# A change to a kernel

A Trainium2 kernel in raw Bass. Each change is traced through the code before it is run; then its result is given, and at the end why.

## The inputs

The reference program's inputs, by name, type and shape:

~~~text
x: float32 [6250, 256]
src: int32 [100000]
dst: int32 [100000]
edge_attr_64: float32 [100000, 64]
L0_gnn_W1: float32 [64, 256]
L0_gnn_b1: float32 [256]
L0_gnn_W2: float32 [256, 256]
L0_gnn_b2: float32 [256]
L0_gnn_U1: float32 [512, 256]
L0_gnn_c1: float32 [256]
L0_gnn_U2: float32 [256, 256]
L0_gnn_c2: float32 [256]
L0_ffn_gate_w: float32 [256, 8]
L0_ffn_gate_b: float32 [8]
L0_ffn_W1: float32 [8, 256, 512]
L0_ffn_b1: float32 [8, 512]
L0_ffn_W2: float32 [8, 512, 256]
L0_ffn_b2: float32 [8, 256]
~~~

## The kernel

This version passes the check below. Parts that the changes do not touch are left out, as marked.

~~~python
import concourse.bass as bass
import numpy as np
from concourse import mybir
from contextlib import ExitStack
F32 = mybir.dt.float32
F32R = mybir.dt.float32r
F16 = mybir.dt.float16
I32 = mybir.dt.int32
ALU = mybir.AluOpType
ACT = mybir.ActivationFunctionType
AX = mybir.AxisListType
P = 128
N_NODES = 6250
N_EDGES = 100000
D = 256
DC = D // P
NRBF = 64
NT = -(-N_NODES // P)
NPAD = NT * P
SUP = 512
ST = SUP // P
NS = -(-N_EDGES // SUP)
EPAD = NS * SUP
HALF_S = NS // 2
WIN = 64
PACK = 1 << 13
AW = NPAD + WIN
GT = 7
NG = NT // GT
GN = GT * P
GH = GN // 2
NE = 8
H = 512
HC = H // P
XB = 512
XT = XB // P
# ... lines 37 to 43 stand in the diff
MSG_SCALE = 2 * H_SCALE
class Alloc:
    def __init__(self, nc, ctx, stage):
        self.nc, self.ctx, self.stage = nc, ctx, stage
    def sb(self, name, shape, dt=F32):
        return self.ctx.enter_context(self.nc.sbuf_tensor(f"{self.stage}_{name}", shape, dt))
    def ps(self, name, shape):
        return self.ctx.enter_context(self.nc.psum_tensor(f"{self.stage}_{name}", shape, F32))
    def sem(self, name):
        return self.ctx.enter_context(self.nc.semaphore(f"{self.stage}_{name}"))
def inverse_root(dve, chain, r, root, v):
    chain(dve.reciprocal(r, root))
    chain(dve.tensor_tensor(root, r, r, ALU.mult))
    chain(dve.tensor_tensor(root, root, v, ALU.mult))
    chain(dve.tensor_scalar(root, root, -0.5, 1.5, ALU.mult, ALU.add))
    chain(dve.tensor_tensor(r, r, root, ALU.mult))
def normalise(nc, x, scaled_h, dst_rows, seg_scratch, seg_table):
    with ExitStack() as ctx:
        a = Alloc(nc, ctx, "norm")
        xin = [a.sb(f"x{i}", [P, GT, D]) for i in range(2)]
# ... lines 64 to 69 left out
        rows = a.sb("dst_rows", [HALF_S, 2, SUP], I32)
        rows_f = a.sb("dst_rows_f", [HALF_S, 2, SUP])
        span = a.sb("span", [HALF_S, 2, 2])
        span_i = a.sb("span_i", [HALF_S, 2, 2], I32)
        flat = a.sb("flat", [1, NS, 2], I32)
        flat_f = a.sb("flat_f", [1, NS])
        zeros = a.sb("zeros", [1, NS])
        upto = a.sb("upto", [1, NS])
        table = a.sb("table", [1, NS, 4], I32)
# ... lines 79 to 81 left out
        rows_in = a.sem("rows_in")
# ... lines 83 to 87 left out
        step = a.sem("vector_step")
# ... lines 89 to 94 left out
        def _(sp):
            sp.dma_start(rows[:], dst_rows).then_inc(rows_in, 16)
            for g in range(NG):
# ... lines 98 to 101 left out
        def _(act):
# ... lines 103 to 106 left out
            for g in range(NG):
# ... lines 108 to 111 left out
                if g == 1:
                    act.wait_ge(table_ready, 1)
                    act.dma_start(seg_table, table[:]).then_inc(table_out, 16)
            act.wait_ge(table_out, 16)
            act.wait_ge(h_out[0], 16 * ((NG + 1) // 2))
            act.wait_ge(h_out[1], 16 * (NG // 2))
        @block.vector
        def _(dve):
            n = [0]
            def link(ins):
                n[0] += 1
                ins.then_inc(step, 1)
                dve.wait_ge(step, n[0])
            def spans():
                dve.wait_ge(rows_in, 16)
# ... lines 127 to 133 left out
            def window_table():
# ... lines 135 to 144 left out
                nc.vector.tensor_copy(table[:, :, 2], upto[:]).then_inc(table_ready, 1)
            spans()
            for g in range(NG):
# ... lines 148 to 156 left out
                nc.vector.tensor_scalar(var[:], mv[:, :, 1], EPS, H_SCALE ** -2, ALU.add, ALU.mult).then_inc(var_ready, 1)
# ... lines 158 to 168 left out
def entry(eng, table, row, column):
    most = (PACK * (NPAD // WIN + 1), NPAD - 1, NS * (NPAD // WIN))[column]
    return eng.value_load(table[0:1, bass.ds(row, 1), column:column + 1].rearrange("o s c -> o (s c)"),
                          min_val=0, max_val=most)
def edges(nc, aggr, rbf, src_cols, dst_cols, scaled_h, seg_table, w1, b1, w2, b2):
    with ExitStack() as ctx:
        a = Alloc(nc, ctx, "edge")
        w1f = a.sb("w1f", [P, D])
        w1hi, w1lo = a.sb("w1hi", [P, D], F32R), a.sb("w1lo", [P, D], F32R)
        w2f = a.sb("w2f", [P, DC, D])
        w2hi, w2lo = a.sb("w2hi", [P, DC, D], F32R), a.sb("w2lo", [P, DC, D], F32R)
        b1c = a.sb("b1c", [P, DC])
# ... lines 181 to 188 left out
        node = a.sb("node", [P, AW])
        table = a.sb("table", [1, NS, 4], I32)
# ... lines 191 to 202 left out
        p1 = a.ps("p1", [P, DC, SUP])
        p2 = [a.ps(f"p2_{i}", [P, ST, D]) for i in range(2)]
        pg = [a.ps(f"pg{i}", [P, DC, 256]) for i in range(2)]
        consts_in = a.sem("consts_in")
# ... lines 207 to 211 left out
        l1_done = a.sem("l1_done")
# ... lines 213 to 215 left out
        l2_done = a.sem("l2_done")
        tanh_done = a.sem("tanh_done")
        rows_in = [a.sem(f"rows_in{i}") for i in range(4)]
# ... lines 219 to 229 left out
        xhi_done = a.sem("xhi_done")
# ... lines 231 to 234 left out
        def _(sp):
            sp.dma_start(src[:], src_cols).then_inc(src_in, 16)
            sp.dma_start(w1f[0:NRBF, :], w1).then_inc(consts_in, 16)
            sp.dma_start(w1f[NRBF:P, :], w1).then_inc(consts_in, 16)
            sp.dma_start(w2f[:], w2.rearrange("(c p) n -> p c n", p=P)).then_inc(consts_in, 16)
            sp.dma_start(b1c[:], b1).then_inc(consts_in, 16)
            sp.dma_start(b2f[0:1, :], b2).then_inc(consts_in, 16)
            sp.dma_start(b2f[32:33, :], b2).then_inc(consts_in, 16)
            sp.dma_start(dst[:], dst_cols).then_inc(consts_in, 16)
            sp.dma_start(table[:], seg_table).then_inc(consts_in, 16)
            sp.dma_start(starts[:], seg_table[0].partition_broadcast(P)).then_inc(consts_in, 16)
            def load(q, u, first):
                if not first:
                    sp.wait_ge(x_split, 2 * q - 2)
                cols = bass.ds(q * (2 * SUP), 2 * SUP)
                sp.dma_start(xr[u][0:NRBF, :], rbf[:, cols]).then_inc(x_in[u], 16)
                sp.dma_start(xr[u][NRBF:P, :], rbf[:, cols]).then_inc(x_in[u], 16)
# ... lines 252 to 257 left out
        def _(pool):
# ... lines 259 to 263 left out
            def gather(k, u, first):
                if not first:
                    pool.wait_ge(msg_done, k - 3)
                nc.gpsimd.tensor_copy(idx[u][:], src[:, bass.ds(k * ST, ST)]).then_inc(idx_copied, 1)
                pool.wait_ge(idx_copied, k + 1)
                pool.sem_inc(idx_seen, 1)
                for t in range(ST):
# ... lines 271 to 273 left out
                    ).then_inc(rows_in[u], 16)
# ... lines 275 to 280 left out
        def _(act):
            act.wait_ge(consts_in, 16 * NCONST)
            def silu(k, u, first):
                act.wait_ge(l1_done, k + 1)
# ... lines 285 to 289 left out
            def round_hi(k, u, first):
                act.wait_ge(silu_done, k + 1)
                if not first:
                    act.wait_ge(l2_done, k - 1)
                nc.scalar.activation(hhi[u][:], hid[u][:], ACT.Copy).then_inc(hi_done, 1)
            def tanh(k, u, first):
                act.wait_ge(l2_done, k + 1)
                if not first:
                    act.wait_ge(mlo_done, k - 1)
                nc.scalar.activation(msg[u][:], p2[u][:], ACT.Tanh, scale=0.5).then_inc(tanh_done, 1)
            def round_msg(k, u, first):
# ... lines 301 to 303 left out
                nc.scalar.activation(mhi[u][:], msg[u % 2][:], ACT.Copy).then_inc(mhi_done, 1)
            def round_x(k, u, first, loaded):
                act.wait_ge(x_in[(u // 2) % 2], loaded)
                if not first:
                    act.wait_ge(l1_done, k - 1)
                part = xr[(u // 2) % 2][:, (u % 2) * SUP:(u % 2 + 1) * SUP]
                nc.scalar.activation(xs[u % 2][:], part, ACT.Copy).then_inc(xhi_done, 1)
            def step(k, u, start, loaded):
# ... lines 312 to 331 left out
        def _(dve):
            n = [0]
            def chain(ins):
                n[0] += 1
                ins.then_inc(prep, 1)
                dve.wait_ge(prep, n[0])
            dve.wait_ge(consts_in, 16 * NCONST)
# ... lines 339 to 353 left out
            def split_x(k, u):
                dve.wait_ge(xhi_done, k + 1)
                part = xr[(u // 2) % 2][:, (u % 2) * SUP:(u % 2 + 1) * SUP]
                nc.vector.tensor_tensor(xs[u % 2][NRBF:P, :], part[NRBF:P, :], xs[u % 2][NRBF:P, :].bitcast(F32),
                                        ALU.subtract).then_inc(x_split, 1)
            def lo(k, u, first):
                dve.wait_ge(hi_done, k + 1)
                if not first:
                    dve.wait_ge(l2_done, k - 1)
                nc.vector.tensor_tensor(hlo[u % 2][:], hid[u % 2][:], hhi[u % 2][:].bitcast(F32),
                                        ALU.subtract).then_inc(lo_done, 1)
            def message(k, u, filled):
                dve.wait_ge(tanh_done, k + 1)
                dve.wait_ge(rows_in[u], filled)
                nc.vector.scalar_tensor_tensor(out=msg[u % 2][:], in0=msg[u % 2][:], scalar=1.0,
                                               in1=ghs[u][:].rearrange("p t d -> p (t d)"),
                                               op0=ALU.add, op1=ALU.mult).then_inc(msg_done, 1)
            def low_msg(k, u, first):
# ... lines 372 to 374 left out
                nc.vector.tensor_tensor(mlo[u][:], msg[u % 2][:], mhi[u][:], ALU.subtract).then_inc(mlo_done, 1)
# ... lines 376 to 383 left out
            def add(k, u, first, word):
                w0 = nc.s_assert_within(word - word // PACK * PACK, 0, NPAD - 1,
                                        skip_runtime_bounds_check_because="it is a node")
# ... lines 387 to 389 left out
                part = aggr[:, :, bass.ds(w0, WIN)]
                nc.vector.tensor_tensor(part, part, pg[u % 2][:, :, 0:WIN], ALU.add).then_inc(sum_added, 1)
                extra(k, u, word)
            def extra(k, u, word):
                with dve.If(word >= PACK):
                    w0 = entry(dve, table, k, 1)
                    before = entry(dve, table, k, 2)
                    with dve.Fori(0, word // PACK) as j:
                        dve.wait_ge(sum_added, k + 1)
                        offset = nc.s_assert_within(
                            j * WIN + WIN, 0, NPAD - 1,
                            skip_runtime_bounds_check_because="it is at most the span of the nodes")
                        start = nc.s_assert_within(
                            w0 + j * WIN + WIN, 0, NPAD - 1,
                            skip_runtime_bounds_check_because="it is at most the superblock's last node")
                        compare(ohx[:], k, offset).then_inc(extra_onehot, 1)
                        dve.wait_ge(extra_sum, before + j + 1)
                        part = aggr[:, :, bass.ds(start, WIN)]
                        nc.vector.tensor_tensor(part, part, pg[u % 2][:, :, 0:WIN], ALU.add)\
                            .then_inc(extra_added, 1)
                        dve.wait_ge(extra_added, before + j + 1)
            def step(k, u, start, filled, ahead=True):
# ... lines 412 to 418 left out
                if start >= 4:
                    word = entry(dve, table, k - 4, 0)
# ... lines 421 to 444 left out
        def _(pe):
            pe.wait_ge(weights_split, 1)
            pe.wait_ge(consts_in, 16 * NCONST)
            mm = nc.tensor.matmul
            def layer1(k, u, first):
# ... lines 450 to 456 left out
                last.then_inc(l1_done, 1)
            def layer2(k, u, first):
# ... lines 459 to 461 left out
                for t in range(ST):
                    out = p2[u % 2][:, t, :]
                    mm(out, one[:], b2parts[:], start=True, stop=False)
                    for c in range(DC):
                        hi = hhi[u % 2][:, c, t * P:(t + 1) * P]
                        lo = hlo[u % 2][:, c, t * P:(t + 1) * P]
# ... lines 468 to 470 left out
                last.then_inc(l2_done, 1)
            def segment(k, u, one_hot):
                for c in range(DC):
                    for t in range(ST):
                        part = slice(t * D + c * P, t * D + (c + 1) * P)
# ... lines 476 to 485 left out
            def extra(k, u, word):
                with pe.If(word >= PACK):
                    before = entry(pe, table, k, 2)
                    with pe.Fori(0, word // PACK) as j:
                        pe.wait_ge(extra_onehot, before + j + 1)
                        segment(k, u, ohx).then_inc(extra_sum, 1)
                    pe.wait_ge(extra_added, before + word // PACK)
            def step(k, u, start):
# ... lines 494 to 496 left out
                if start >= 4:
                    word = entry(pe, table, k - 4, 0)
# ... lines 499 to 512 left out
def nodes(nc, aggr, route, x, scaled_h, x1_rows, lists, results, u1, c1, u2, c2, gate_w, gate_b):
    slot_a, slot_b, weight_a, weight_b, fill, _, _ = route
    with ExitStack() as ctx:
        a = Alloc(nc, ctx, "node")
        BF = mybir.dt.bfloat16
        zeros = a.sb("zeros", [P, 1, D])
# ... lines 519 to 524 left out
        ident = a.sb("ident", [P, P])
# ... lines 526 to 555 left out
        pt = a.ps("pt", [P, 2, 512])
# ... lines 557 to 562 left out
        consts_in = a.sem("consts_in")
# ... lines 564 to 568 left out
        turned = a.sem("turned")
# ... lines 570 to 594 left out
        def rows(ap, g):
            return ap[bass.ds(g * GN, GN), :].rearrange("(t p) d -> p t d", p=P)
        @block.sync
        def _(sp):
            sp.dma_start(u1f[:], u1.rearrange("(c p) n -> p c n", p=P)).then_inc(consts_in, 16)
            sp.dma_start(u2f[:], u2.rearrange("(c p) n -> p c n", p=P)).then_inc(consts_in, 16)
            sp.dma_start(gw[:], gate_w.rearrange("(c p) n -> p c n", p=P)).then_inc(consts_in, 16)
            sp.dma_start(c1c[:], c1).then_inc(consts_in, 16)
            sp.dma_start(c2r[:], c2.partition_broadcast(P)).then_inc(consts_in, 16)
            sp.dma_start(gb[:], gate_b.partition_broadcast(P)).then_inc(consts_in, 16)
            def load(g, u, early):
                if not early:
                    sp.wait_ge(x1_done, g - 1)
                sp.dma_start(xg[u][:], rows(x, g)).then_inc(x_in[u], 16)
                sp.dma_start(hg[u][:], rows(scaled_h, g)).then_inc(x_in[u], 16)
            def clear(g):
                out = results[bass.ds(g * (CLEAR * P), CLEAR * P), :].rearrange("(t p) d -> p t d", p=P)
                sp.dma_start(out, zeros[:].broadcast_to([P, CLEAR, D])).then_inc(cleared, 16)
            def store(g, u):
                clear(g)
                sp.wait_ge(x1_done, g + 1)
                sp.dma_start(rows(x1_rows, g), x1[u][:]).then_inc(x1_out[u], 16)
# ... lines 617 to 627 left out
            sp.wait_ge(cleared, 16 * NG)
            sp.wait_ge(x1_out[0], 16 * ((NG + 1) // 2))
            sp.wait_ge(x1_out[1], 16 * (NG // 2))
        @block.gpsimd
        def _(pool):
            nc.gpsimd.memset(ident[:], 0.0).then_inc(mask_zero, 1)
# ... lines 634 to 636 left out
            nc.gpsimd.memset(zeros[:], 0.0).then_inc(masks, 1)
# ... lines 638 to 644 left out
            def scatter(g, u):
                pool.wait_ge(slots_done, g + 1)
                pool.sem_inc(slots_seen, 1)
# ... lines 648 to 656 left out
            pool.wait_ge(f_sent[0], 16 * 2 * GT * ((NG + 1) // 2))
            pool.wait_ge(f_sent[1], 16 * 2 * GT * (NG // 2))
# ... lines 659 to 665 left out
        def _(act):
            act.wait_ge(consts_in, 16 * NCONST)
            def copy(n, out):
                act.wait_ge(turned, n + 1)
# ... lines 670 to 678 left out
            def step(k, u):
# ... lines 680 to 704 left out
        def _(pe):
            mm = nc.tensor.matmul
            pe.wait_ge(consts_in, 16 * NCONST)
            pe.wait_ge(masks, 5)
            pe.wait_ge(prep, 1)
            def turn(n, tiles, c):
# ... lines 711 to 715 left out
                last.then_inc(turned, 1)
# ... lines 717 to 754 left out
            def step(k, u, next_loaded):
# ... lines 756 to 799 left out
        def _(dve):
            dve.wait_ge(consts_in, 16 * NCONST)
            nc.vector.tensor_scalar(u1f[:, 0:DC, :], u1f[:, 0:DC, :], 1 / H_SCALE, None, ALU.mult)
            nc.vector.tensor_scalar(u1f[:, DC:, :], u1f[:, DC:, :], 1 / MSG_SCALE, None, ALU.mult).then_inc(prep, 1)
# ... lines 804 to 808 left out
            def linker(sem, g, per_group):
                n = [0]
                def link(ins):
                    n[0] += 1
                    assert n[0] <= per_group
                    ins.then_inc(sem, 1)
                    dve.wait_ge(sem, g * per_group + n[0])
                return link
            def base(g, u, loaded):
                link = linker(base_links, g, 2)
                dve.wait_ge(x_in[u], loaded)
                if not isinstance(g, int) or g >= 2:
                    dve.wait_ge(x1_out[u], (g // 2) * 16 if isinstance(g, int) else (loaded - 32) // 2)
                    dve.wait_ge(f_sent[u], (g // 2) * (32 * GT) if isinstance(g, int) else (loaded - 32) * GT)
# ... lines 823 to 832 left out
            def norm(g, u):
# ... lines 834 to 838 left out
                dve.sem_inc(stats_seen, 1)
# ... lines 840 to 855 left out
            def shift(g):
# ... lines 857 to 861 left out
                nc.vector.tensor_tensor(logit[:], logit[:], top[:].unsqueeze(2).broadcast_to([P, GT, NE]),
                                        ALU.subtract).then_inc(shift_done, 1)
            def router(g):
# ... lines 865 to 871 left out
                other = prob[:].unsqueeze(2).broadcast_to(wide)
                own = prob[:].unsqueeze(3).broadcast_to(wide)
                nc.vector.tensor_tensor(beats[:], other, own, ALU.is_gt)
                link(nc.vector.tensor_tensor(ties[:], other, own, ALU.is_equal))
                link(nc.vector.tensor_tensor(ties[:], ties[:], lower[:].unsqueeze(1).broadcast_to(wide), ALU.mult))
                link(nc.vector.tensor_tensor(beats[:], beats[:], ties[:], ALU.add))
                link(nc.vector.tensor_reduce(rank[:], beats[:], AX.X, ALU.add))
# ... lines 879 to 881 left out
                tiles = bass.ds(g * GT, GT)
                link(nc.vector.tensor_tensor(pick[:], first[:], prob[:], ALU.mult))
                nc.vector.tensor_reduce(weight_a[:, tiles], pick[:], AX.X, ALU.add)
                link(nc.vector.tensor_tensor(rank[:], second[:], prob[:], ALU.mult))
                nc.vector.tensor_reduce(weight_b[:, tiles], rank[:], AX.X, ALU.add)
            def route(g, u):
                link = linker(route_links, g, 3)
                dve.wait_ge(place_done, g + 1)
                link(nc.vector.tensor_tensor(place[:], pplace.rearrange("p (t e) -> p t e", e=NE),
                                             fill[:].unsqueeze(1).broadcast_to([P, GT, NE]), ALU.add))
                nc.vector.tensor_tensor(fill[:], fill[:], ptotal, ALU.add)
                nc.vector.tensor_tensor(first[:], first[:], place[:], ALU.mult)
                link(nc.vector.tensor_tensor(second[:], second[:], place[:], ALU.mult))
                nc.vector.tensor_reduce(slot_f[:, 0, :], first[:], AX.X, ALU.add)
                link(nc.vector.tensor_reduce(slot_f[:, 1, :], second[:], AX.X, ALU.add))
                tiles = bass.ds(g * GT, GT)
                nc.vector.tensor_copy(slot_a[:, tiles], slot_f[:, 0, :])
                nc.vector.tensor_copy(slot_b[:, tiles], slot_f[:, 1, :])
# ... lines 900 to 902 left out
            def step(k, u, next_loaded):
                fixed = isinstance(k, int)
                if not fixed or k >= 1:
                    shift(k - 1)
                if not fixed or k < NG:
                    update(k, u)
                if not fixed or k >= 1:
                    router(k - 1)
                if not fixed or k < NG:
                    norm(k, u)
                if not fixed or k >= 1:
                    route(k - 1, 1 - u)
                if not fixed or k < NG - 1:
                    base(k + 1, 1 - u, next_loaded)
            base(0, 0, 32)
            step(0, 0, 32)
            step(1, 1, 64)
            with dve.Fori(1, LOOPS) as i:
                for u in range(2):
                    step(i * 2 + u, u, i * 32 + (32 if u == 0 else 64))
            for k in range(NG - 1, NG + 1):
                step(k, k % 2, None)
def experts(nc, route, lists, results, w1, b1, w2, b2):
    slot_a, slot_b, _, _, fill, index_a, index_b = route
    with ExitStack() as ctx:
        a = Alloc(nc, ctx, "exp")
        count = a.sb("count", [P, NE])
# ... lines 930 to 964 stand in the diff
        xhi_done = a.sem("xhi_done")
        xlo_done = a.sem("xlo_done")
        l1_done = a.sem("l1_done")
        gelu_done = a.sem("gelu_done")
# ... lines 969 to 1019 stand in the diff
            nc.gpsimd.memset(ident[:], 0.0).then_inc(ident_done, 1)
# ... lines 1021 to 1058 stand in the diff
            def chain(ins):
                n[0] += 1
                ins.then_inc(prep, 1)
                dve.wait_ge(prep, n[0])
# ... lines 1063 to 1142 stand in the diff
                        mm(p1[:, j, :], hi, xhi[:, c, :], start=c == 0, stop=False)
                        mm(p1[:, j, :], hi, xlo[:, c, :], start=False, stop=False)
# ... lines 1145 to 1165 stand in the diff
        a = Alloc(nc, ctx, "comb")
        x1 = [a.sb(f"x1_{i}", [P, GT, D]) for i in range(2)]
        ya = [a.sb(f"ya{i}", [P, GT, D]) for i in range(2)]
        yb = [a.sb(f"yb{i}", [P, GT, D]) for i in range(2)]
        x1_in = [a.sem(f"x1_in{i}") for i in range(2)]
        y_in = [a.sem(f"y_in{i}") for i in range(2)]
        half_done = a.sem("half_done")
        sum_done = a.sem("sum_done")
        sent = [a.sem(f"sent{i}") for i in range(2)]
        block = ctx.enter_context(nc.Block())
        x_v = x1_rows.rearrange("(g t p) d -> g p t d", p=P, t=GT)
        o_v = out.rearrange("(g t p) d -> g p t d", p=P, t=GT)
        @block.sync
        def _(sp):
            for g in range(NG):
                if g >= 2:
                    sp.wait_ge(sent[g % 2], 16 * (g // 2))
                sp.dma_start(x1[g % 2][:], x_v[g]).then_inc(x1_in[g % 2], 16)
        @block.gpsimd
        def _(pool):
            for g in range(NG):
                if g >= 2:
                    pool.wait_ge(sum_done, g - 1)
                for t in range(GT):
                    for slot, y in ((index_a, ya), (index_b, yb)):
                        nc.gpsimd.indirect_dma_start(
                            out=y[g % 2][:, t, :], out_offset=None, in_=results,
                            in_offset=bass.IndirectOffsetOnAxis(ap=slot[:, g * GT + t:g * GT + t + 1], axis=0),
                        ).then_inc(y_in[g % 2], 16)
        @block.vector
        def _(dve):
            for g in range(NG):
                dve.wait_ge(x1_in[g % 2], 16 * (g // 2 + 1))
                dve.wait_ge(y_in[g % 2], 16 * 2 * GT * (g // 2 + 1))
                for step, (weight, y) in enumerate(((weight_a, ya), (weight_b, yb))):
                    for t in range(GT):
                        tile = g * GT + t
                        last = nc.vector.scalar_tensor_tensor(
                            out=x1[g % 2][:, t, :], in0=y[g % 2][:, t, :], scalar=weight[:, tile:tile + 1],
                            in1=x1[g % 2][:, t, :], op0=ALU.mult, op1=ALU.add)
                    if step == 0:
# ... lines 1207 to 1210 left out
        def _(act):
            for g in range(NG):
                act.wait_ge(sum_done, g + 1)
                act.dma_start(o_v[g], x1[g % 2][:]).then_inc(sent[g % 2], 16)
            act.wait_ge(sent[0], 16 * ((NG + 1) // 2))
            act.wait_ge(sent[1], 16 * (NG // 2))
def build(nc, x, src_cols, dst_cols, dst_rows, rbf, w1, b1, w2, b2, u1, c1, u2, c2,
          gate_w, gate_b, ew1, eb1, ew2, eb2, out):
    scaled_h = nc.dram_tensor("scaled_h", (NPAD, D), F32, kind="Internal").ap()
    seg_scratch = nc.dram_tensor("seg_scratch", (NS, 2), I32, kind="Internal").ap()
    seg_table = nc.dram_tensor("seg_table", (1, NS, 4), I32, kind="Internal").ap()
    x1_rows = nc.dram_tensor("x1_rows", (NPAD, D), F32, kind="Internal").ap()
    lists = nc.dram_tensor("lists", (NE * LIST, D), F32, kind="Internal").ap()
    results = nc.dram_tensor("results", (RES, D), F32, kind="Internal").ap()
    with ExitStack() as ctx:
        a = Alloc(nc, ctx, "all")
        route = (a.sb("slot_a", [P, NT]), a.sb("slot_b", [P, NT]),
                 a.sb("weight_a", [P, NT]), a.sb("weight_b", [P, NT]), a.sb("fill", [P, NE]),
                 a.sb("index_a", [P, NT], I32), a.sb("index_b", [P, NT], I32))
        with ExitStack() as inner:
            aggr = inner.enter_context(nc.sbuf_tensor("aggr", [P, DC, AW], F32))
            normalise(nc, x, scaled_h, dst_rows, seg_scratch, seg_table)
            edges(nc, aggr, rbf, src_cols, dst_cols, scaled_h, seg_table, w1, b1, w2, b2)
            nodes(nc, aggr, route, x, scaled_h, x1_rows, lists, results, u1, c1, u2, c2, gate_w, gate_b)
        experts(nc, route, lists, results, ew1, eb1, ew2, eb2)
        combine(nc, route, x1_rows, results, out)
def kernel(**inputs):
# ... lines 1238 to 1240 left out
    def padded(a, rows, value=0):
        return np.concatenate([a, np.full((rows - a.shape[0], *a.shape[1:]), value, a.dtype)])
    src = padded(v["src"], EPAD)
    dst = padded(v["dst"], EPAD, NPAD - 1)
    arrays = {
        "x": padded(v["x"], NPAD),
        "src_cols": src.reshape(NS * ST, P).T,
        "dst_cols": dst.reshape(NS * ST, P).T,
        "dst_rows": dst.reshape(2, HALF_S, SUP).transpose(1, 0, 2),
        "rbf": padded(v["edge_attr_64"], EPAD).T,
        "w1": v["L0_gnn_W1"],
        "b1": v["L0_gnn_b1"].reshape(DC, P).T,
        "w2": v["L0_gnn_W2"],
        "b2": v["L0_gnn_b2"].reshape(1, D),
        "u1": v["L0_gnn_U1"],
        "c1": v["L0_gnn_c1"].reshape(DC, P).T,
        "u2": v["L0_gnn_U2"],
        "c2": v["L0_gnn_c2"],
        "gate_w": v["L0_ffn_gate_w"],
        "gate_b": v["L0_ffn_gate_b"],
# ... lines 1261 to 1267 stand in the diff
    for name, a in arrays.items():
        feeds[f"in_{name}"] = np.ascontiguousarray(a)
        args.append(nc.dram_tensor(f"in_{name}", a.shape, mybir.dt.from_np(a.dtype), kind="ExternalInput").ap())
    out = nc.dram_tensor("out", (NPAD, D), F32, kind="ExternalOutput").ap()
    build(nc, *args, out)
    result = run_bass_kernel_spmd(nc, [feeds], core_ids=[0])
    return result.results[0]["out"][:N_NODES]
~~~

## The check

Each version is built for the chip and then run in the instruction-level simulator with its race detector on. The run must end, and the outputs must be finite and agree with the reference within bounds. A version can fail by a data race, a semaphore race, a deadlock, NaN or inf, wrong values, a read of memory that it has not written, or a refusal by the build. The simulator fills memory that was never written with NaN and refuses most reads of bytes that still belong to an earlier tile. The race detector takes semaphore waits and drains, with what follows from them, as order. Queue order serves between TensorE's matmuls and transposes, except in the row-tile case below; on another engine it does not order a compute instruction's write after an earlier compute instruction's read, whatever the distance. It also counts as data races, when nothing orders them, two engines on one PSUM bank and 32-partition quadrant, reads included; two matmuls from different row tiles of one tiling mode into one bank and quadrant; and two Pool instructions in which different Q7 cores both read or both write the same 16 partitions, the cores being counted from each operand's start partition. A wait on an engine's compute instruction covers its earlier compute instructions. Most reads of SBUF or PSUM bytes last written under another tensor's name are refused, padding included.

## Change 1, to the kernel above

~~~diff
--- before.py
+++ after.py
@@ -37,7 +37,9 @@
 LIST = NPAD + XB
 MOST = -(-NPAD // XB)
 ALL = 2 * NPAD // XB + NE
-CLEAR = -(-ALL * XB // (NG * P))
+LISTED = 1 << MOST.bit_length()
+WHY = "ALL blocks hold two rows per node however they are routed"
+CLEAR = -(-(ALL + 1) * XB // (NG * P))
 RES = CLEAR * NG * P
 EPS = 1e-5
 H_SCALE = 512.0
@@ -930,35 +932,40 @@
         count_i = a.sb("count_i", [P, NE], I32)
         blocks_i = a.sb("blocks_i", [P, NE], I32)
         blocks_f = a.sb("blocks_f", [P, NE])
+        packed = a.sb("packed", [P, NE])
         upto = a.sb("upto", [P, NE])
         nought = a.sb("nought", [P, NE])
         shift = a.sb("shift", [P, NE])
-        moved = [a.sb(f"moved{i}", [P, NT]) for i in range(2)]
-        table = a.sb("table", [P, NE, 4], I32)
+        moved = [[a.sb(f"moved{c}{i}", [P, NT]) for i in range(2)] for c in "ab"]
+        table = a.sb("table", [P, NE, 2], I32)
         zeros = a.sb("zeros", [P, XT, D])
         ident = a.sb("ident", [P, P])
-        w1f = a.sb("w1f", [P, DC, H])
-        w2f = a.sb("w2f", [P, HC, D])
+        w1f = [a.sb(f"w1f{i}", [P, DC, H]) for i in range(2)]
+        w2f = [a.sb(f"w2f{i}", [P, HC, D]) for i in range(2)]
         w1hi = [a.sb(f"w1hi{i}", [P, DC, H], F32R) for i in range(2)]
         w1lo = [a.sb(f"w1lo{i}", [P, DC, H], F32R) for i in range(2)]
         w2hi = [a.sb(f"w2hi{i}", [P, HC, D], F32R) for i in range(2)]
         w2lo = [a.sb(f"w2lo{i}", [P, HC, D], F32R) for i in range(2)]
         b1c = a.sb("b1c", [P, NE, HC])
-        b2r = a.sb("b2r", [P, NE, D])
+        b2c = a.sb("b2c", [P, NE, DC])
         rows = a.sb("rows", [P, XT, D])
         xhi, xlo = a.sb("xhi", [P, DC, XB], F32R), a.sb("xlo", [P, DC, XB], F32R)
         g = a.sb("g", [P, HC, XB])
         ghi, glo = a.sb("ghi", [P, HC, XB], F32R), a.sb("glo", [P, HC, XB], F32R)
+        yt = a.sb("yt", [P, DC, XB])
         y = a.sb("y", [P, XT, D])
-        pt = a.ps("pt", [P, DC, XB])
+        px = a.ps("px", [P, 2, 512])
+        pt = px[:].rearrange("p b n -> p (b n)").rearrange("p (c n) -> p c n", c=DC)
+        py = px[:].rearrange("p b n -> p (b n)").rearrange("p (t d) -> p t d", d=D)
         p1 = a.ps("p1", [P, HC, XB])
-        p2 = a.ps("p2", [P, XT, D])
+        p2 = a.ps("p2", [P, DC, XB])
         consts_in = a.sem("consts_in")
         zero_done = a.sem("zero_done")
         ident_done = a.sem("ident_done")
         table_done = a.sem("table_done")
-        tails_out = a.sem("tails_out")
-        w_in = a.sem("w_in")
+        upto_done = a.sem("upto_done")
+        tails_out = [a.sem(f"tails_out{i}") for i in range(2)]
+        w_in = [a.sem(f"w_in{i}") for i in range(2)]
         w_split = a.sem("w_split")
         rows_in = a.sem("rows_in")
         turned = a.sem("turned")
@@ -969,51 +976,69 @@
         ghi_done = a.sem("ghi_done")
         glo_done = a.sem("glo_done")
         l2_done = a.sem("l2_done")
+        yt_done = a.sem("yt_done")
+        returned = a.sem("returned")
         y_done = a.sem("y_done")
         y_seen = a.sem("y_seen")
         y_out = a.sem("y_out")
+        y_free = a.sem("y_free")
         prep = a.sem("prep")
+        index_links = a.sem("index_links")
         split_step = a.sem("split_step")
         block = ctx.enter_context(nc.Block())
         def entry(eng, e, column, most):
             return eng.value_load(table[0:1, bass.ds(e, 1), column:column + 1].rearrange("o s c -> o (s c)"),
                                   min_val=0, max_val=most)
-        def each_block(eng, e, body):
-            blocks = entry(eng, e, 0, MOST)
+        def blocks_of(eng, e):
+            word = entry(eng, e, 0, ALL * LISTED + MOST)
+            before = nc.s_assert_within(word // LISTED, 0, ALL, skip_runtime_bounds_check_because=WHY)
+            blocks = nc.s_assert_within(word - word // LISTED * LISTED, 0, MOST,
+                                        skip_runtime_bounds_check_because="NPAD rows fill MOST blocks")
+            return blocks, before
+        def each_block(eng, blocks, before, body):
             with eng.If(blocks > 0):
-                before = entry(eng, e, 1, ALL)
                 with eng.Fori(0, blocks) as q:
-                    m = nc.s_assert_within(before + q, 0, ALL - 1, skip_runtime_bounds_check_because=
-                                           "ALL blocks hold two rows per node however they are routed")
+                    m = nc.s_assert_within(before + q, 0, ALL - 1, skip_runtime_bounds_check_because=WHY)
                     body(m, q)
+        def all_blocks(eng):
+            blocks, before = blocks_of(eng, NE - 1)
+            return nc.s_assert_within(before + blocks, 0, ALL, skip_runtime_bounds_check_because=WHY)
         @block.sync
         def _(sp):
-            sp.dma_start(b1c[:], b1).then_inc(consts_in, 16)
-            sp.dma_start(b2r[:], b2.partition_broadcast(P)).then_inc(consts_in, 16)
+            def weights(e, u):
+                sp.dma_start(w1f[u][:], w1[bass.ds(e * D, D), :].rearrange("(c p) n -> p c n", p=P))\
+                    .then_inc(w_in[u], 16)
+                sp.dma_start(w2f[u][:], w2[bass.ds(e * H, H), :].rearrange("(c p) n -> p c n", p=P))\
+                    .then_inc(w_in[u], 16)
+            def tail(e, u):
+                row = entry(sp, e, 1, NPAD)
+                out = lists[bass.ds(row + e * LIST, XB), :].rearrange("(t p) d -> p t d", p=P)
+                sp.dma_start(out, zeros[:]).then_inc(tails_out[u], 16)
+            def load(m, row):
+                sp.wait_ge(turned, m + 1)
+                sp.dma_start(rows[:], lists[bass.ds(row, XB), :].rearrange("(t p) d -> p t d", p=P))\
+                    .then_inc(rows_in, 16)
+            weights(0, 0)
+            weights(1, 1)
             sp.wait_ge(zero_done, 1)
             sp.wait_ge(table_done, 1)
-            for e in range(NE):
-                row = entry(sp, e, 2, NPAD)
-                out = lists[bass.ds(row + e * LIST, XB), :].rearrange("(t p) d -> p t d", p=P)
-                sp.dma_start(out, zeros[:]).then_inc(tails_out, 16)
-            def weights(e):
-                sp.dma_start(w1f[:], w1[bass.ds(e * D, D), :].rearrange("(c p) n -> p c n", p=P)).then_inc(w_in, 16)
-                sp.dma_start(w2f[:], w2[bass.ds(e * H, H), :].rearrange("(c p) n -> p c n", p=P)).then_inc(w_in, 16)
-            def load(m, row):
-                sp.wait_ge(turned, m)
-                sp.dma_start(rows[:], lists[bass.ds(row, XB), :].rearrange("(t p) d -> p t d", p=P))\
-                    .then_inc(rows_in, 16)
-            weights(0)
-            sp.wait_ge(tails_out, 16 * NE)
-            with sp.Fori(0, NE) as e:
-                sp.wait_ge(w_split, e + 1)
-                more = nc.s_assert_within(
-                    e + 1 - (e + 1) // NE, 0, NE - 1,
-                    skip_runtime_bounds_check_because="e < NE; the last load is of expert NE - 1 again")
-                weights(more)
-                each_block(sp, e, lambda m, q: load(m, e * LIST + q * XB))
-            load(entry(sp, NE - 1, 1, ALL) + entry(sp, NE - 1, 0, MOST), 0)
-            sp.wait_ge(w_in, 32 * (NE + 1))
+            for e in range(2):
+                tail(e, e)
+            with sp.Fori(0, NE // 2) as i:
+                for u in range(2):
+                    e = i * 2 + u
+                    blocks, before = blocks_of(sp, e)
+                    sp.wait_ge(tails_out[u], i * 16 + 16)
+                    each_block(sp, blocks, before, lambda m, q: load(m, e * LIST + q * XB))
+                    sp.wait_ge(w_split, e + 1)
+                    behind = nc.s_assert_within(e + 2 - (e + 2) // NE * NE, 0, NE - 1,
+                                                skip_runtime_bounds_check_because="it is a remainder by NE")
+                    weights(behind, u)
+                    tail(behind, u)
+            load(all_blocks(sp), 0)
+            for u in range(2):
+                sp.wait_ge(w_in[u], 32 * (NE // 2 + 1))
+                sp.wait_ge(tails_out[u], 16 * (NE // 2 + 1))
         @block.gpsimd
         def _(pool):
             nc.gpsimd.memset(zeros[:], 0.0).then_inc(zero_done, 1)
@@ -1021,38 +1046,67 @@
             pool.wait_ge(ident_done, 1)
             nc.gpsimd.affine_select(out=ident[:], in_=ident[:], compare_op=ALU.not_equal, fill=1.0, base=0,
                                     pattern=[[-1, P]], channel_multiplier=1).then_inc(ident_done, 1)
+            pool.sem_inc(y_free, 1)
+            n = [0]
+            def link(ins):
+                n[0] += 1
+                ins.then_inc(index_links, 1)
+                pool.wait_ge(index_links, n[0])
+            pool.wait_ge(upto_done, 1)
+            link(nc.gpsimd.tensor_scalar(shift[:], upto[:], 1.0, float(XB), ALU.add, ALU.mult))
+            for e in range(NE - 1, 0, -1):
+                link(nc.gpsimd.tensor_tensor(shift[:, e:e + 1], shift[:, e:e + 1], shift[:, e - 1:e], ALU.subtract))
+            link(nc.gpsimd.tensor_scalar(shift[:, 1:NE], shift[:, 1:NE], float(LIST), None, ALU.subtract))
+            pairs = ((slot_a, moved[0]), (slot_b, moved[1]))
+            for slot, (total, part) in pairs:
+                last = nc.gpsimd.tensor_scalar(total[:], slot[:], shift[:, 0:1], None, ALU.add)
+            link(last)
+            for e in range(1, NE):
+                for slot, (total, part) in pairs:
+                    last = nc.gpsimd.tensor_scalar(part[:], slot[:], float(e * LIST), shift[:, e:e + 1],
+                                                   ALU.is_ge, ALU.mult)
+                link(last)
+                for slot, (total, part) in pairs:
+                    last = nc.gpsimd.tensor_tensor(total[:], total[:], part[:], ALU.add)
+                link(last)
+            nc.gpsimd.tensor_copy(index_a[:], moved[0][0][:])
+            nc.gpsimd.tensor_copy(index_b[:], moved[1][0][:])
             pool.wait_ge(table_done, 1)
-            def store(m, row):
-                pool.wait_ge(y_done, m + 1)
+            def store(m):
+                pool.wait_ge(y_done, m + 2)
                 pool.sem_inc(y_seen, 1)
-                pool.dma_start(results[bass.ds(row, XB), :].rearrange("(t p) d -> p t d", p=P), y[:])\
+                pool.dma_start(results[bass.ds(m * XB, XB), :].rearrange("(t p) d -> p t d", p=P), y[:])\
                     .then_inc(y_out, 16)
+                pool.wait_ge(y_out, m * 16 + 16)
+                pool.sem_inc(y_free, 1)
             with pool.Fori(0, NE) as e:
-                each_block(pool, e, lambda m, q: store(m, m * XB))
-            total = entry(pool, NE - 1, 1, ALL) + entry(pool, NE - 1, 0, MOST)
-            pool.wait_ge(y_out, total * 16)
+                each_block(pool, *blocks_of(pool, e), lambda m, q: store(m))
+            store(all_blocks(pool))
         @block.scalar
         def _(act):
+            act.dma_start(b1c[:], b1).then_inc(consts_in, 16)
+            act.dma_start(b2c[:], b2).then_inc(consts_in, 16)
             act.wait_ge(consts_in, 32)
             act.wait_ge(table_done, 1)
+            def column(bias, e, c):
+                return bias[:, bass.ds(e, 1), c:c + 1].rearrange("p o c -> p (o c)")
             def round_x(m):
-                act.wait_ge(turned, m + 1)
-                act.wait_ge(l1_done, m * HC)
-                nc.scalar.activation(xhi[:], pt[:], ACT.Copy).then_inc(xhi_done, 1)
+                act.wait_ge(turned, m + 2)
+                nc.scalar.activation(xhi[:], pt, ACT.Copy).then_inc(xhi_done, 1)
             def body(m, e):
-                for c in range(HC):
-                    act.wait_ge(l1_done, m * HC + c + 1)
-                    act.wait_ge(glo_done, m * HC)
-                    nc.scalar.activation(g[:, c, :], p1[:, c, :], ACT.Gelu,
-                                         bias=b1c[:, bass.ds(e, 1), c:c + 1].rearrange("p o c -> p (o c)"))\
+                for j in range(HC):
+                    act.wait_ge(l1_done, m * HC + j + 1)
+                    act.wait_ge(glo_done, m * HC + 1)
+                    nc.scalar.activation(g[:, j, :], p1[:, j, :], ACT.Gelu, bias=column(b1c, e, j))\
                         .then_inc(gelu_done, 1)
-                    act.wait_ge(gelu_done, m * HC + c + 1)
-                    act.wait_ge(l2_done, m)
-                    nc.scalar.activation(ghi[:, c, :], g[:, c, :], ACT.Copy).then_inc(ghi_done, 1)
                 round_x(m + 1)
+                act.wait_ge(l2_done, m + 2)
+                for c in range(DC):
+                    last = nc.scalar.activation(yt[:, c, :], p2[:, c, :], ACT.Identity, bias=column(b2c, e, c))
+                last.then_inc(yt_done, 1)
             round_x(0)
             with act.Fori(0, NE) as e:
-                each_block(act, e, lambda m, q: body(m, e))
+                each_block(act, *blocks_of(act, e), lambda m, q: body(m, e))
         @block.vector
         def _(dve):
             n = [0]
@@ -1063,80 +1117,82 @@
             for e in range(NE):
                 last = nc.vector.tensor_scalar(count[:, e:e + 1], fill[:, e:e + 1], float(e * LIST), None,
                                                ALU.subtract)
+            nc.vector.memset(nought[:], 0.0)
             chain(last)
-            chain(nc.vector.tensor_copy(count_i[:], count[:]))
+            nc.vector.tensor_copy(table[:, :, 1], count[:])
             chain(nc.vector.tensor_scalar(blocks_f[:], count[:], float(XB - 1), None, ALU.add))
             chain(nc.vector.tensor_copy(blocks_i[:], blocks_f[:]))
             chain(nc.vector.tensor_scalar(blocks_i[:], blocks_i[:], XB.bit_length() - 1, None,
                                           ALU.logical_shift_right))
             chain(nc.vector.tensor_copy(blocks_f[:], blocks_i[:]))
-            chain(nc.vector.memset(nought[:], 0.0))
             chain(nc.vector.tensor_tensor_scan(upto[:], blocks_f[:], nought[:], 0.0, ALU.add, ALU.add))
-            chain(nc.vector.tensor_tensor(upto[:], upto[:], blocks_f[:], ALU.subtract))
-            nc.vector.tensor_copy(table[:, :, 0], blocks_i[:])
-            nc.vector.tensor_copy(table[:, :, 2], count_i[:])
-            nc.vector.tensor_copy(table[:, :, 1], upto[:]).then_inc(table_done, 1)
+            nc.vector.tensor_tensor(upto[:], upto[:], blocks_f[:], ALU.subtract).then_inc(upto_done, 1)
+            dve.wait_ge(upto_done, 1)
+            chain(nc.vector.tensor_scalar(packed[:], upto[:], float(LISTED), None, ALU.mult))
+            chain(nc.vector.tensor_tensor(packed[:], packed[:], blocks_f[:], ALU.add))
+            nc.vector.tensor_copy(table[:, :, 0], packed[:]).then_inc(table_done, 1)
+            nc.vector.memset(yt[:], 0.0).then_inc(yt_done, 1)
+            for start in (xlo_done, glo_done, y_done):
+                dve.sem_inc(start, 1)
             dve.wait_ge(table_done, 1)
-            dve.wait_ge(consts_in, 32)
-            def split(e, u, loaded, step):
-                dve.wait_ge(w_in, loaded)
-                nc.vector.tensor_copy(w1hi[u][:], w1f[:])
-                nc.vector.tensor_copy(w2hi[u][:], w2f[:]).then_inc(split_step, 1)
+            def split(u, loaded, step):
+                dve.wait_ge(w_in[u], loaded)
+                nc.vector.tensor_copy(w1hi[u][:], w1f[u][:])
+                nc.vector.tensor_copy(w2hi[u][:], w2f[u][:]).then_inc(split_step, 1)
                 dve.wait_ge(split_step, step)
-                nc.vector.tensor_tensor(w1lo[u][:], w1f[:], w1hi[u][:].bitcast(F32), ALU.subtract)
-                nc.vector.tensor_tensor(w2lo[u][:], w2f[:], w2hi[u][:].bitcast(F32), ALU.subtract)\
+                nc.vector.tensor_tensor(w1lo[u][:], w1f[u][:], w1hi[u][:].bitcast(F32), ALU.subtract)
+                nc.vector.tensor_tensor(w2lo[u][:], w2f[u][:], w2hi[u][:].bitcast(F32), ALU.subtract)\
                     .then_inc(w_split, 1)
             def x_low(m):
                 dve.wait_ge(xhi_done, m + 1)
-                dve.wait_ge(l1_done, m * HC)
-                nc.vector.tensor_tensor(xlo[:], pt[:], xhi[:].bitcast(F32), ALU.subtract).then_inc(xlo_done, 1)
-            def body(m, e):
-                for c in range(HC):
-                    dve.wait_ge(ghi_done, m * HC + c + 1)
-                    dve.wait_ge(l2_done, m)
-                    nc.vector.tensor_tensor(glo[:, c, :], g[:, c, :], ghi[:, c, :].bitcast(F32), ALU.subtract)\
+                nc.vector.tensor_tensor(xlo[:], pt, xhi[:].bitcast(F32), ALU.subtract).then_inc(xlo_done, 1)
+            def leave(m):
+                dve.wait_ge(returned, m + 1)
+                dve.wait_ge(y_free, m + 1)
+                nc.vector.tensor_copy(y[:], py).then_inc(y_done, 1)
+            def body(m):
+                for j in range(HC):
+                    dve.wait_ge(gelu_done, m * HC + j + 1)
+                    nc.vector.tensor_copy(ghi[:, j, :], g[:, j, :]).then_inc(ghi_done, 1)
+                    dve.wait_ge(ghi_done, m * HC + j + 1)
+                    nc.vector.tensor_tensor(glo[:, j, :], g[:, j, :], ghi[:, j, :].bitcast(F32), ALU.subtract)\
                         .then_inc(glo_done, 1)
                 x_low(m + 1)
-                dve.wait_ge(l2_done, m + 1)
-                dve.wait_ge(y_out, m * 16)
-                nc.vector.tensor_tensor(y[:], p2[:], b2r[:, bass.ds(e, 1), :].broadcast_to([P, XT, D]),
-                                        ALU.add).then_inc(y_done, 1)
-            chain(nc.vector.tensor_scalar(shift[:], upto[:], float(XB), None, ALU.mult))
-            for e in range(NE - 1, 0, -1):
-                chain(nc.vector.tensor_tensor(shift[:, e:e + 1], shift[:, e:e + 1], shift[:, e - 1:e],
-                                              ALU.subtract))
-            chain(nc.vector.tensor_scalar(shift[:, 1:NE], shift[:, 1:NE], float(LIST), None, ALU.subtract))
-            for slot, index in ((slot_a, index_a), (slot_b, index_b)):
-                chain(nc.vector.tensor_copy(moved[0][:], slot[:]))
-                for e in range(1, NE):
-                    chain(nc.vector.tensor_scalar(moved[1][:], slot[:], float(e * LIST), shift[:, e:e + 1],
-                                                  ALU.is_ge, ALU.mult))
-                    chain(nc.vector.tensor_tensor(moved[0][:], moved[0][:], moved[1][:], ALU.add))
-                chain(nc.vector.tensor_copy(index[:], moved[0][:]))
-            split(0, 0, 32, 1)
+                leave(m)
+            split(0, 32, 1)
             x_low(0)
             with dve.Fori(0, NE // 2) as i:
                 for u in range(2):
                     e = i * 2 + u
-                    dve.wait_ge(l2_done, entry(dve, e, 1, ALL))
-                    split(e + 1, (u + 1) % 2, e * 32 + 64, e + 2)
-                    each_block(dve, e, lambda m, q: body(m, e))
+                    blocks, before = blocks_of(dve, e)
+                    dve.wait_ge(l2_done, before + 1)
+                    split(1 - u, i * 32 + (32 if u == 0 else 64), e + 2)
+                    each_block(dve, blocks, before, lambda m, q: body(m))
+            leave(all_blocks(dve))
         @block.tensor
         def _(pe):
             mm = nc.tensor.matmul
+            pe.sem_inc(turned, 1)
+            pe.sem_inc(l2_done, 1)
             pe.wait_ge(ident_done, 2)
             pe.wait_ge(table_done, 1)
             def turn(m):
                 pe.wait_ge(rows_in, m * 16 + 16)
-                pe.wait_ge(xlo_done, m)
+                if not isinstance(m, int):
+                    pe.wait_ge(y_done, m)
                 for c in range(DC):
                     for t in range(XT):
                         last = nc.tensor.transpose(pt[:, c, t * P:(t + 1) * P], rows[:, t, c * P:(c + 1) * P],
                                                    ident[:])
                 last.then_inc(turned, 1)
+            def turn_back(m):
+                for t in range(XT):
+                    for c in range(DC):
+                        last = nc.tensor.transpose(py[:, t, c * P:(c + 1) * P], yt[:, c, t * P:(t + 1) * P],
+                                                   ident[:])
+                last.then_inc(returned, 1)
             def body(m, u):
-                pe.wait_ge(xlo_done, m + 1)
-                pe.wait_ge(gelu_done, m * HC)
+                pe.wait_ge(xlo_done, m + 2)
                 for j in range(HC):
                     for c in range(DC):
                         hi, lo = (w[u][:, c, j * P:(j + 1) * P] for w in (w1hi, w1lo))
@@ -1145,21 +1201,29 @@
                         last = mm(p1[:, j, :], lo, xhi[:, c, :], start=False, stop=c == DC - 1)
                     last.then_inc(l1_done, 1)
                 turn(m + 1)
-                pe.wait_ge(glo_done, m * HC + HC)
-                pe.wait_ge(y_done, m)
-                for t in range(XT):
-                    for j in range(HC):
-                        hi, lo = (x[:, j, t * P:(t + 1) * P] for x in (ghi, glo))
-                        mm(p2[:, t, :], hi, w2hi[u][:, j, :], start=j == 0, stop=False)
-                        mm(p2[:, t, :], hi, w2lo[u][:, j, :], start=False, stop=False)
-                        last = mm(p2[:, t, :], lo, w2hi[u][:, j, :], start=False, stop=j == HC - 1)
+                pe.wait_ge(yt_done, m + 1)
+                for j in range(HC):
+                    if j == HC - 1:
+                        pe.wait_ge(xlo_done, m + 3)
+                        turn_back(m)
+                    pe.wait_ge(glo_done, m * HC + j + 2)
+                    for c in range(DC):
+                        hi, lo = (w[u][:, j, c * P:(c + 1) * P] for w in (w2hi, w2lo))
+                        mm(p2[:, c, :], hi, ghi[:, j, :], start=j == 0, stop=False)
+                        mm(p2[:, c, :], hi, glo[:, j, :], start=False, stop=False)
+                        last = mm(p2[:, c, :], lo, ghi[:, j, :], start=False, stop=j == HC - 1)
                 last.then_inc(l2_done, 1)
             turn(0)
             with pe.Fori(0, NE // 2) as i:
                 for u in range(2):
                     e = i * 2 + u
+                    blocks, before = blocks_of(pe, e)
                     pe.wait_ge(w_split, e + 1)
-                    each_block(pe, e, lambda m, q: body(m, u))
+                    each_block(pe, blocks, before, lambda m, q: body(m, u))
+            total = all_blocks(pe)
+            pe.wait_ge(yt_done, total + 1)
+            pe.wait_ge(xlo_done, total + 2)
+            turn_back(total)
 def combine(nc, route, x1_rows, results, out):
     _, _, weight_a, weight_b, _, index_a, index_b = route
     with ExitStack() as ctx:
@@ -1261,7 +1325,7 @@
         "ew1": v["L0_ffn_W1"].reshape(NE * D, H),
         "eb1": v["L0_ffn_b1"].reshape(NE, HC, P).transpose(2, 0, 1),
         "ew2": v["L0_ffn_W2"].reshape(NE * H, D),
-        "eb2": v["L0_ffn_b2"],
+        "eb2": v["L0_ffn_b2"].reshape(NE, DC, P).transpose(2, 0, 1),
     }
     nc = bacc.Bacc("TRN2", target_bir_lowering=False, num_devices=1)
     feeds, args = {}, []
~~~

### Trace

1. The hunks in order.
   - Constants: `LISTED`, `WHY`, and `CLEAR` computed from `ALL + 1`.
   - Buffers: `w1f` and `w2f` doubled, four `moved` tiles, `b2c` for `b2r`, new `packed` and `yt`. `pt` and `py` are two views of one `px`, and `p2` is now `[P, DC, XB]`. New semaphores: `upto_done`, `yt_done`, `returned`, `y_free`, `index_links`, with pairs for `tails_out` and `w_in`.
   - SP: weights prefetched two experts ahead, tails spread over the loop.
   - Pool: index shifting, and stores delayed by one block.
   - ACT: bias loads, gelu, and `yt` from `p2`.
   - DVE: table, `ghi`/`glo`, `leave`.
   - PE: second layer transposed, `turn_back`, a final `turn_back(total)`.
   - Host: `eb2` as `[P, NE, DC]`.

2. Constants. MOST = 13, so LISTED = 16. ALL = 24 + 8 = 32. The largest word is 32*16+13 = 525, exact in fp32. CLEAR = ceil(33*512/6272) = 3, so RES = 18816 rows. The last store starts at row 32*512 at most and ends at 16896. In bounds.

3. Space. The large SBUF tiles are zeros 4096, ident 512, w1f/w2f 16384, split weights 32768, rows 4096, xhi/xlo 8192, g 8192, ghi/glo 16384, yt 4096 and y 4096, near 99 KB. PSUM is px 2 banks, p1 4, p2 2: exactly 8. Fits.

4. Layout of layer 2. lhsT is `w2hi[u][:, j, c*P:(c+1)*P]` and rhs is `ghi[:, j, :]`, giving d on partitions and 512 tokens in one bank. The bias `b2c[p, e, c]` matches d = c*P+p. `turn_back` turns each 128x128 piece to `py[:, t, c*P:...]`, so rows are tokens again. The values agree.

5. Vector table. `memset(nought)` comes between `last` and `chain(last)`. Is `nought` covered before the scan? Later chained waits on the same engine cover it. `table[:, :, 1]` reads `count` after its chain, and `table_done` sits on a later instruction. `upto_done` is waited on by both Pool and DVE. Closed.

6. Pool indices. shift[0] = (0+1)*512. Block m's result must therefore be stored at row (m+1)*512. Each pair of operations is linked before it is read or overwritten. `store(m)` waits for `y_done` m+2 and writes row m*512. `leave(m)` copies what `turn_back(m)` turned, which is the `yt` of block m-1. `store(0)` writes the zero block. Consistent.

7. Weights. `weights(0,0)` and `weights(1,1)` give 32 each. At e=0 DVE waits `w_in[1]` >= 32; at e=1 `w_in[0]` >= 64, fed by SP after `w_split` >= 1; at e=7 it waits for 160 = 5*32, and `w_in[0]` receives experts 0, 2, 4, 6 and 0 again. `w1hi[1-u]` is overwritten after `l2_done` >= before+1, which means every earlier block finished layer 2. Closed.

8. Tails. `tails_out[u]` >= 16i+16 matches one tail per trip. At e=6 `tail(0, 0)` rewrites rows from count0, and `load(all_blocks(sp), 0)` reads rows 0 to 511 with no wait on `tails_out[0]` for it. They overlap only if count0 < 512, while the mean is 12544/8 = 1568. Data dependent. Two empty experts in a row would also stall SP at `w_split`; that is equally unlikely.

9. Steady trip m on PE. L1 waits `xlo_done` m+2, that is `x_low(m)`, which follows all `glo` of m-1 on DVE and thus every gelu read of `p1`. `turn(m+1)` waits `y_done` m+1. With the starting `sem_inc`, `leave(k)` brings `y_done` to k+2, so this is `leave(m-1)`. L2 waits `yt_done` m+1, meaning ACT has read `p2` of m-1. Before the last j, `xlo_done` m+3 covers both readers of `pt`, since `x_low(m+1)` waited for `xhi_done` m+2. Then `turn_back(m)` writes `px`. Its earlier reader `leave(m-1)` is covered by the wait in `turn(m+1)`. Closed in the loop.

10. Other buffers. `ghi`/`glo` of m are written after `gelu_done`, behind L1(m) and so behind L2(m-1) on PE. `g` waits `glo_done` m*HC+1. `yt` of m is written after `l2_done` m+2, which covers `turn_back(m)`. `y` waits `y_free` m+1, and Pool raises it only after `y_out` is full. `xhi` of m+1 follows `turned` m+3, after L1(m). Starting increments: the first ACT increment of `yt_done` needs `l2_done` 2, which PE gives only after its wait for `yt_done` 1. No ambiguity.

11. Last trip, T = total, say T = 28. In `body(27)`: `turn(28)` waits `y_done` >= 28, which is `leave(26)`. `turn_back(27)` writes `px` and raises `returned` to 28. DVE's `leave(27)` waits `returned` >= 28 and `y_free` >= 28, then executes `nc.vector.tensor_copy(y[:], py)`, reading both banks of `px`, and raises `y_done` to 29.

12. After the loops PE runs `pe.wait_ge(yt_done, total + 1)`, `pe.wait_ge(xlo_done, total + 2)` and `turn_back(total)`. What orders `turn_back(28)`, a write of `px`, after the read in `leave(27)`? There is no `turn(29)`, so no wait for `y_done` >= 29.
   - `xlo_done` >= 30 is `x_low(28)`, issued in DVE `body(27)` just before `leave(m)`; it covers earlier DVE work only.
   - `yt_done` >= 29 comes from ACT after `l2_done` >= 29, raised by PE itself; ACT's other waits in that trip are `l1_done`, `glo_done` and `turned`, none behind `leave(27)`.
   - `glo_done` waits of block 27 also precede `leave(27)`.
   - PE's `w_split` waits were met by splits before the last expert's bodies.
   No path leads from `leave(27)` to `turn_back(28)`.

13. Consequence. The last transposes may overwrite `py` while VectorE copies the previous block. It is the same bytes and the same banks and quadrants; the Trainium skill's PSUM page requires a TensorE write and a VectorE read of one bank and quadrant to be kept apart by a semaphore. `leave(27)` can also be late, since it waits for the store DMA through `y_free`. The missing edge is independent of routing as long as there is at least one block.

14. Ranking. Nothing earlier stalls: `turn(m+1)`, the loads and the stores chain forward with real counts. The fault certain in the order relation is the unguarded final `turn_back(total)` against `leave(total - 1)` on `px`. The tail overlap of step 8 is only possible. The forecast is a data race at the end of the experts stage.

Verdict before the run: it fails with a data race (chance of passing: 5 in 100).

### Result

The version failed with a data race.

~~~text
PsumBankConflict: PSUM bank conflict (core 0): PE WRITE(exp_px) and the earlier DVE READ(exp_px) both use PSUM bank 0, partitions 0-31, and nothing orders them: the earlier instruction is DVE instruction #2218 and engine PE is only synchronized with DVE instructions through #2217.
Prior Instruction I-6462 : DVE TensorCopy wait:S[exp_y_free]>=R[DVE_tmp_6458] out=[dt.float32@exp_y_set:[[1024, 128], [1, 1024]]] in=[dt.float32@exp_px_set:[[1024, 128], [1, 1024]]]  update:S[exp_y_done]++1
Current Instruction I-6798 :  PE Matmult wait:S[exp_xlo_done]>=R[PE_tmp_6795] out=[dt.float32@exp_px_set:[[1024, 128], [1, 128]]] in=[dt.float32@exp_ident_set:[[128, 128], [1, 128]], dt.float32@exp_yt_set:[[1024, 128], [1, 128]]] start_tensor_calc=True stop_tensor_calc=True is_transpose=True tile_size=(128, 128) tile_position=(0, 0) 
~~~

## Why change 1 failed

Another version passed the same check. Against the failing version (the hunks that bear on the fault; 7 others are left out):

~~~diff
--- before.py
+++ after.py
@@ -1223,6 +1229,7 @@
             total = all_blocks(pe)
             pe.wait_ge(yt_done, total + 1)
             pe.wait_ge(xlo_done, total + 2)
+            pe.wait_ge(y_done, total + 1)
             turn_back(total)
 def combine(nc, route, x1_rows, results, out):
     _, _, weight_a, weight_b, _, index_a, index_b = route
~~~

The final `turn_back(total)` writes `px` with nothing ordering it after the last `leave` in the DVE loop. Take total = 28. DVE's body(27) runs `x_low(28)`, which raises `xlo_done` to 30, and then `leave(27)`, which reads `py` and raises `y_done` to 29. PE waits only for `yt_done` 29 and `xlo_done` 30, and neither lies behind that copy. Inside the loop, `pe.wait_ge(y_done, m)` in the next `turn` covers it; after the last body no further turn runs. The message fits: the copy waiting on `exp_y_free` is DVE #2218 and PE is synchronised through #2217, which is likely that last `x_low`. PE's transpose into `exp_px` carries the `xlo_done` wait.

The repair's `pe.wait_ge(y_done, total + 1)` waits for 29, the increment of that very copy, so it is a cure.

The deciding rule is the message's: one bank and 32-partition quadrant used by two engines needs an order. The Trainium skill's PSUM page agrees and describes `PSUM_COLLISION` with wrong data for colliding readers. A chip could be harmed, since `leave(27)` also waits for `y_free` and so for the previous store; a late copy could also take the next block's values (not run).

The trace in hindsight. Steps 11 to 13 decided it, with the right pair and counts. Step 2 is false: "CLEAR = ceil(33*512/6272) = 3, so RES = 18816". NG is 7, so NG * P = 896, CLEAR = 19 and RES = 17024; the last store ends at 16896, so it still fits. The result settles that no order reaches PE through ACT. For other routings the result does not settle the doubts of step 8, the stall over two empty experts and the overlap for `count0 < 512`; the message concerns neither, and the printed hunk does not touch them.

To carry over. When a software-pipelined loop gets a drained last stage outside it, list every wait the loop's next trip supplied for the shared PSUM buffer, and check that the epilogue repeats the one on its last reader.
